# A change to a kernel

A Trainium2 kernel in raw Bass for eight cores. Each change is traced through the code before it is run; then its result is given, and at the end why.

## The inputs

From the reference program:

~~~python
kernel_name = 'mk_prb_d2_jaxref_1024_3c4736'
~~~

The reference program's inputs, by name, type and shape, before any split over the cores:

~~~text
L0_attn_x: float32 [8, 2048, 1024]
L0_attn_gamma: float32 [1024]
L0_attn_w_q: float32 [1024, 128]
L0_attn_w_kv: float32 [1024, 256]
L0_attn_w_out: float32 [128, 1024]
L0_ffn_Wr: float32 [1024, 8]
L0_ffn_br: float32 [8]
L0_ffn_W1: float32 [8, 1024, 4096]
L0_ffn_b1: float32 [8, 4096]
L0_ffn_W2: float32 [8, 4096, 1024]
L0_ffn_b2: float32 [8, 1024]
L1_attn_W_Q: float32 [32, 1024, 32]
L1_attn_W_K: float32 [32, 1024, 32]
L1_attn_W_V: float32 [2048, 1024, 1]
L1_attn_W_O: float32 [2048, 1, 1024]
L1_attn_b_Q: float32 [32, 32]
L1_attn_b_K: float32 [32, 32]
L1_attn_b_V: float32 [2048, 1]
L1_attn_virtual_k: float32 [16, 32, 32]
L1_attn_virtual_v: float32 [16, 2048, 1]
L1_ffn_W1: float32 [4096, 1024]
L1_ffn_b1: float32 [4096]
L1_ffn_W2: float32 [1024, 4096]
L1_ffn_b2: float32 [1024]
~~~

## The kernel

This version passes the check below. Parts that the changes do not touch are left out, as marked.

~~~python
import numpy as np
import ml_dtypes
from contextlib import ExitStack
import concourse.bass as bass
import concourse.mybir as mybir
from concourse.bass_utils import run_bass_kernel_spmd
F32 = mybir.dt.float32
BF16 = mybir.dt.bfloat16
I32 = mybir.dt.int32
U8 = mybir.dt.uint8
AX = mybir.AxisListType.X
OP = mybir.AluOpType
ACT = mybir.ActivationFunctionType
D = 1024
DT = 8
VKV = 16
ROT_BASE = 10000.0
EXP_SHIFT = -20.0
QSC = 0.25
L1QSC = 32.0 ** -0.5
bfdt = ml_dtypes.bfloat16
SLOTS = 128
# ... lines 23 to 29 stand in the diff
    c["ident16"] = np.eye(128, dtype=np.float32).astype(bfdt)
    c["ones_row_bf"] = np.ones((1, 128), dtype=np.float32).astype(bfdt)
    pos = np.arange(T, dtype=np.float64)
    freq = ROT_BASE ** (np.arange(16, dtype=np.float64) / 16.0)
    ang = pos[None, :] / freq[(np.arange(128) % 16)][:, None]
# ... lines 35 to 42 left out
    c["pflip"] = pf.astype(bfdt)
# ... lines 44 to 58 left out
CSHAPES = dict(ident32=(128, 128, F32), ident16=(128, 128, BF16),
               ones_row_bf=(1, 128, BF16),
               pflip=(128, 128, BF16),
# ... lines 62 to 65 left out
T = 2048
NT = T // 128
NCH = T // 512
def build():
    nc = bass.Bass("TRN2", target_bir_lowering=False)
    dt = nc.dram_tensor
    x_in = dt("x", [T, D], F32, kind="ExternalInput").ap()
# ... lines 73 to 84 left out
    wvf1 = dt("L1_WV", [D, 2048], F32, kind="ExternalInput").ap()
# ... lines 86 to 101 left out
    o_out = dt("o", [T, D], F32, kind="ExternalOutput").ap()
    xn_rows = dt("xn_rows", [T, D], BF16, kind="Internal").ap()
    xs = dt("xs", [NTILE * SLOTS, D], BF16, kind="Internal").ap()
    ys = dt("ys", [NTILE * SLOTS, D], F32, kind="Internal").ap()
    q_sc = dt("q_sc", [8, 128, T], BF16, kind="Internal").ap()
    k_sc = dt("k_sc", [8, 128, T + VKV], BF16, kind="Internal").ap()
# ... lines 108 to 114 left out
    def sbl(st, name, shape, ty, **kw):
        count[0] += 1
        return st.enter_context(nc.sbuf_tensor(f"{name}_{count[0]}", list(shape), ty, **kw))
    live_sems = []
    def sem(name):
        live_sems.append(nc.alloc_semaphore(name=name))
        return live_sems[-1]
# ... lines 122 to 126 left out
    xnT = sbl(st_xn, "xnT", (128, DT, T), BF16, side="right")
    acc = sbl(st_acc, "acc", (128, NT, D), F32, side="right")
    consts = {nm: sbl(es, "s_" + nm, (p_, f_), ty) for nm, (p_, f_, ty) in CSHAPES.items()}
# ... lines 130 to 132 left out
    gate = sbl(es, "gate", (128, NT), F32)
    slot_i = sbl(es, "slot_i", (128, NT), I32)
# ... lines 135 to 145 left out
    PS = [pA[:, 0:512], pA[:, 512:1024], pB[:, 0:512], pB[:, 512:1024],
          pC[:, 0:512], pC[:, 512:1024], pD[:, 0:512], pD[:, 512:1024]]
    PSB = [p.bitcast(BF16) for p in PS]
    ident32, ident16 = consts["ident32"], consts["ident16"]
    ones_row_bf, ones_row_f32 = consts["ones_row_bf"], consts["ones_sq_f32"][0:1, :]
    def phase_setup(d_x):
# ... lines 152 to 154 left out
        with ExitStack() as st:
# ... lines 156 to 165 left out
            with nc.Block() as block:
                @block.sync
                def _(sp):
                    for nm in CSHAPES:
                        sp.dma_start(out=consts[nm][:], in_=ci[nm]).then_inc(d_const, 16)
                    for g in range(4):
                        sp.dma_start(out=acc[:, 4 * g:4 * g + 4, :],
                                     in_=x_in.rearrange("(i p) d -> p i d", p=128)[:, 4 * g:4 * g + 4, :]
                                     ).then_inc(d_x[g], 16)
                    sp.wait_ge(d_const, 16 * len(CSHAPES))
# ... lines 176 to 190 left out
                def _(pe):
                    pe.wait_ge(d_const, 16 * len(CSHAPES))
                    pe.wait_ge(d_par, 16 * 7)
                    for k, (src, dst, p_) in enumerate(todo):
                        if k >= 2:
                            pe.wait_ge(v_ev, k - 1)
                        pe.matmul(PS[k % 2][:, 0:p_], lhsT=src, rhs=ident32[0:p_, 0:p_],
                                  start=True, stop=True).then_inc(p_tr, 1)
                @block.vector
                def _(dve):
                    for k, (src, dst, p_) in enumerate(todo):
                        dve.wait_ge(p_tr, k + 1)
                        dve.tensor_copy(dst, PS[k % 2][:, 0:p_]).then_inc(v_ev, 1)
                    dve.wait_ge(d_par, 16 * 7)
                    dve.wait_ge(v_ev, len(todo))
                    for a in range(DT):
                        dve.tensor_scalar(out=wqkv_b[:, a, 0:128], in0=wqf[:, a, 0:128],
                                          scalar1=gamma_c[:, a:a + 1], scalar2=QSC,
                                          op0=OP.mult, op1=OP.mult)
# ... lines 210 to 225 stand in the diff
            std = sbl(st, "ln_std", (128, NT), F32)
            rstd = sbl(st, "ln_rstd", (128, NT), F32)
            nmr = sbl(st, "ln_nmr", (128, NT), F32)
            s_col = sbl(st, "ln_scol", (128, NT), F32)
# ... lines 230 to 259 stand in the diff
                        act.wait_ge(v_var, g + 1)
                        act.activation(std[:, 4 * g:4 * g + 4], vare[:, 4 * g:4 * g + 4],
                                       ACT.Sqrt).then_inc(a_sd, 1)
                        act.wait_ge(v_rs, g + 1)
# ... lines 264 to 289 stand in the diff
                            dve.drain()
                            for i in range(4 * g, 4 * g + 4):
                                dve.bn_aggr(mv[:, i, :], stats[:, i % 4, :, :].rearrange("p a b -> p (a b)"))
                            dve.drain()
                            dve.tensor_scalar(out=vare[:, 4 * g:4 * g + 4], in0=mv[:, 4 * g:4 * g + 4, 1],
                                              scalar1=1e-5, scalar2=None, op0=OP.add).then_inc(v_var, 1)
                        if g >= 1:
                            for i in range(4 * g - 4, 4 * g):
                                dve.wait_ge(p_xt, i + 1)
                                dve.tensor_copy(xnT[:, :, i * 128:(i + 1) * 128],
                                                PSB[i % 4].rearrange("p (a t) -> p a t", a=DT)
                                                ).then_inc(v_xt, 1)
                        if g < 4:
                            dve.wait_ge(a_sd, g + 1)
                            dve.reciprocal(rstd[:, 4 * g:4 * g + 4], std[:, 4 * g:4 * g + 4])
                            dve.drain()
# ... lines 306 to 321 stand in the diff
                        pe.wait_ge(a_xn, i + 1)
                        if i >= 4:
                            pe.wait_ge(v_xt, i - 3)
                        for a in range(DT):
                            ins = pe.transpose(PSB[i % 4][:, a * 128:(a + 1) * 128],
                                               xnb[:, i % 4, a * 128:(a + 1) * 128], ident16[:])
                        ins.then_inc(p_xt, 1)
    def tern_src(k):
        return (w1_1 if k < 16 else w2_1)[:, (k % 16) * 2048:(k % 16 + 1) * 2048]
    def tern_dst(k):
        return (w1t_sc if k < 16 else w2t_sc)[:, (k % 16) * 2048:(k % 16 + 1) * 2048]
    def phase_l0_state(s_tok, qT, q_tok, M_b, M_c, redc):
        d_bd, v_one, d_z, v_z = sem("st_dbd"), sem("st_one"), sem("st_dz"), sem("st_vz")
        d_t, a_ab = [sem("st_dt0"), sem("st_dt1")], sem("st_aab")
        p_q, a_q, v_kv, p_st, p_tr, a_tr = (sem("st_pq"), sem("st_aq"), sem("st_vkv"), sem("st_pst"),
                                            sem("st_ptr"), sem("st_atr"))
        with ExitStack() as st:
# ... lines 339 to 342 left out
            wbuf = sbl(st, "wbuf", (128, 2, 2048), F32)
            wabs = sbl(st, "wabs", (128, 2048), BF16)
            zrow = sbl(st, "zrow", (128, D), BF16)
            with nc.Block() as block:
                @block.sync
                def _(sp):
                    sp.dma_start(out=bdmask[:], in_=bdmask_in).then_inc(d_bd, 16)
                    for k in range(TERN_A):
                        if k >= 2:
                            sp.wait_ge(a_ab, k - 1)
                        sp.dma_start(out=wbuf[:, k % 2, :], in_=tern_src(k)).then_inc(d_t[k % 2], 16)
# ... lines 354 to 361 left out
                def _(pe):
                    def project(i):
                        if i >= 2:
                            pe.wait_ge(a_q, i - 1)
                        for a in range(DT):
                            ins = pe.matmul(PS[5 + i % 2][:, 0:384], lhsT=xnT[:, a, i * 128:(i + 1) * 128],
# ... lines 368 to 395 left out
                def _(act):
                    act.wait_ge(v_one, 1)
                    for i in range(NT + 1):
                        if i < NT:
# ... lines 400 to 404 left out
                            act.activation(q_tok[:, i, :], ps[:, 0:128], ACT.Copy,
                                           scale=s_tok[:, i:i + 1]).then_inc(a_q, 1)
# ... lines 407 to 417 left out
                def _(dve):
                    dve.memset(vx[:, :, :, 16:17], 1.0).then_inc(v_one, 1)
                    dve.memset(zrow[:], 0.0).then_inc(v_z, 1)
                    for i in range(NT):
# ... lines 422 to 424 left out
                        for hf in range(2):
                            ins = dve.tensor_tensor(
# ... lines 427 to 447 left out
        d_wo, d_y, g_x = sem("o_dwo"), sem("o_dy"), sem("o_gx")
        d_t, a_ab, v_rd, p_rd = [sem("o_dt0"), sem("o_dt1")], sem("o_aab"), sem("o_vrd"), sem("o_prd")
# ... lines 450 to 464 left out
                def _(sp):
                    for k in range(TERN_A, 32):
                        j = k - TERN_A
                        if j >= 2:
                            sp.wait_ge(a_ab, j - 1)
                        sp.dma_start(out=wbuf[:, j % 2, :], in_=tern_src(k)).then_inc(d_t[j % 2], 16)
                @block.gpsimd
                def _(pool):
                    pool.dma_start(out=wo_b[:], in_=wo0).then_inc(d_wo, 16)
                    for i in range(NT):
                        pool.wait_ge(a_y, i + 1)
                        pool.tensor_tensor(out=acc[:, i, :], in0=acc[:, i, :], in1=yat[:, i % 2, :],
                                           op=OP.add).then_inc(g_x, 1)
                        pool.wait_ge(g_x, i + 1)
                        pool.dma_start(out=o_out[i * 128:(i + 1) * 128, :], in_=acc[:, i, :]).then_inc(d_y, 16)
                    pool.wait_ge(d_y, 16 * NT)
# ... lines 481 to 575 left out
    def phase_route():
        d_rc, d_xr = sem("r_dc"), sem("r_dxr")
        d_sc = [sem(f"r_dsc{j}") for j in range(4)]
        p_lg, v_df, a_ex, v_oh, p_rk, v_sl, v_tb = (sem("r_plg"), sem("r_vdf"), sem("r_aex"), sem("r_voh"),
                                                    sem("r_prk"), sem("r_vsl"), sem("r_vtb"))
        with ExitStack() as st:
# ... lines 582 to 606 left out
            with nc.Block() as block:
                @block.sync
                def _(sp):
                    for nm in RSHAPES:
                        sp.dma_start(out=rc[nm][:], in_=ci[nm]).then_inc(d_rc, 16)
                    sp.dma_start(out=xn_tok[:], in_=xn_rows.rearrange("(i p) d -> p i d", p=128)
                                 ).then_inc(d_xr, 16)
# ... lines 614 to 636 left out
                def _(act):
                    act.wait_ge(v_df, 1)
                    act.activation(ex[:], df[:], ACT.Exp).then_inc(a_ex, 1)
                @block.vector
                def _(dve):
# ... lines 642 to 694 left out
                    dve.drain()
                    dve.tensor_reduce(et[:, 1:NTILE + 1], past[:], AX, OP.add)
                    dve.drain()
                    dve.tensor_scalar(out=et[:, 1:NTILE + 1], in0=et[:, 1:NTILE + 1], scalar1=7.0, scalar2=None,
                                      op0=OP.min)
                    dve.drain()
                    dve.tensor_tensor(out=ch[:], in0=et[:, 1:NTILE + 1], in1=et[:, 0:NTILE], op=OP.not_equal)
                    dve.drain()
# ... lines 703 to 705 left out
                    dve.drain()
                    dve.tensor_tensor(out=at[:], in0=at[:], in1=ch[:], op=OP.add)
                    dve.drain()
# ... lines 709 to 711 left out
                    dve.tensor_scalar(out=etab_i[0:1, 2, :], in0=et[0:1, 1:NTILE + 1], scalar1=16384.0, scalar2=None,
                                      op0=OP.mult).then_inc(v_tb, 1)
                @block.gpsimd
                def _(pool):
                    pool.wait_ge(d_xr, 16)
                    pool.wait_ge(v_sl, 1)
                    for i in range(NT):
                        if i >= 4:
                            pool.wait_ge(d_sc[i % 4], 16 * (i // 4))
                        pool.indirect_dma_start(
                            out=xs[:, :], out_offset=bass.IndirectOffsetOnAxis(ap=slot_i[:, i:i + 1], axis=0),
                            in_=xn_tok[:, i, :], in_offset=None).then_inc(d_sc[i % 4], 16)
                    for j in range(4):
                        pool.wait_ge(d_sc[j], 16 * NT // 4)
    def turn_piece(dve, k, j, wbuf, tbuf, tlow, d_t, d_ts, v_tt):
        dve.wait_ge(d_t[j % 2], 16 * (j // 2 + 1))
        if j >= 1:
            dve.wait_ge(v_tt, j)
        dve.tensor_scalar(out=tlow[:], in0=wbuf[:, j % 2, :], scalar1=thr[:, k // 16, 1:2], scalar2=None, op0=OP.is_lt)
        if j >= 2:
            dve.wait_ge(d_ts[j % 2], 16 * (j // 2))
        dve.drain()
        dve.scalar_tensor_tensor(out=tbuf[:, j % 2, :], in0=wbuf[:, j % 2, :], scalar=thr[:, k // 16, 0:1],
                                 in1=tlow[:], op0=OP.is_gt, op1=OP.subtract).then_inc(v_tt, 1)
    def phase_moe():
        d_w1 = [sem(f"m_dw1{c}") for c in range(8)]
        d_w2 = [sem(f"m_dw2{c}") for c in range(8)]
        d_b2, d_b1, d_xs = [[sem(f"m_{n}{s}") for s in range(2)] for n in ("db2", "db1", "dxs")]
        d_y = [sem("m_dy0"), sem("m_dy1")]
        p_x, v_x, p_1, a_1, p_2, v_y = sem("m_px"), sem("m_vx"), sem("m_p1"), sem("m_a1"), sem("m_p2"), sem("m_vy")
# ... lines 742 to 748 stand in the diff
            tlow = sbl(st, "tlow", (128, 2048), BF16)
            W1b = sbl(st, "W1b", (128, 8, DT, 512), BF16)
            W2b = sbl(st, "W2b", (128, 8, 4, D), BF16)
            xr = sbl(st, "xr", (128, 2, D), BF16)
            xsT = sbl(st, "xsT", (128, 2, DT, SLOTS), BF16)
            h = sbl(st, "h", (128, NH, 4, SLOTS), BF16)
            b1t = sbl(st, "b1t", (128, 2, 32), F32)
            b2t = sbl(st, "b2t", (1, 2, D), BF16)
            yst = sbl(st, "yst", (128, 2, D), F32)
            with nc.Block() as block:
# ... lines 759 to 798 left out
                def _(sp):
                    for t in range(-1, NTILE + 1):
                        n = t + 1
                        if n < NTILE:
# ... lines 803 to 808 left out
                            with sp.register(f"b1_at{n}") as br:
                                sp.reg_load(br, etab_i[0:1, 2, n:n + 1])
                                b1_at = sp.snap(br, donate=True, min_val=0, max_val=7 * 16384, out_of_modulus=4)
                                sp.dma_start(out=b1t[:, n % 2, :], in_=b1_0[bass.ds(b1_at, 16384)].bitcast(F32)
                                             .rearrange("(p f) -> p f", p=128)).then_inc(d_b1[n % 2], 16)
                        for j in pieces(t):
                            if j >= 2:
                                sp.wait_ge(v_tt, j - 1)
                            sp.dma_start(out=wbuf[:, j % 2, :], in_=tern_src(j)).then_inc(d_t[j % 2], 16)
                            if j >= 1:
# ... lines 819 to 825 stand in the diff
                            y = t - 1
                            sp.wait_ge(v_y, 2 * (y + 1))
                            sp.dma_start(out=ys[y * SLOTS:(y + 1) * SLOTS, :], in_=yst[:, y % 2, :]
# ... lines 829 to 835 stand in the diff
                        pe.wait_ge(d_xs[t % 2], 16 * (t // 2 + 1))
                        if t >= 1:
                            pe.wait_ge(v_x, t)
                        for a in range(DT):
                            ins = pe.transpose(PSB[3][:, a * 128:(a + 1) * 128],
                                               xr[:, t % 2, a * 128:(a + 1) * 128], ident16[:])
                        ins.then_inc(p_x, 1)
                    def first(u):
# ... lines 844 to 849 left out
                        for f in range(4):
                            for a in range(DT):
                                ins = pe.matmul(PS[u % 3][:, f * SLOTS:(f + 1) * SLOTS],
                                                lhsT=W1b[:, c, a, f * 128:(f + 1) * 128],
                                                rhs=xsT[:, t % 2, a, :], start=(a == 0), stop=(a == DT - 1))
                        ins.then_inc(p_1, 1)
                    def second(w):
# ... lines 857 to 863 left out
                        for dch in range(2):
# ... lines 865 to 868 left out
                            for f in range(4):
                                ins = pe.matmul(ps, lhsT=h[:, w % NH, f, :],
                                                rhs=W2b[:, c, f, dch * 512:(dch + 1) * 512],
                                                start=False, stop=(c == 7 and f == 3))
                            ins.then_inc(p_2, 1)
# ... lines 874 to 883 left out
                def _(act):
                    for u in range(8 * NTILE):
                        t, c = u // 8, u % 8
                        if c == 0:
                            act.wait_ge(d_b1[t % 2], 16 * (t // 2 + 1))
                        if u >= NH:
                            act.wait_ge(p_2, 2 * (u - NH) + 2)
                        act.wait_ge(p_1, u + 1)
                        for f in range(4):
                            ins = act.activation(h[:, u % NH, f, :], PS[u % 3][:, f * SLOTS:(f + 1) * SLOTS],
                                                 ACT.Relu, bias=b1t[:, t % 2, 4 * c + f:4 * c + f + 1])
                        ins.then_inc(a_1, 1)
                @block.vector
                def _(dve):
                    def take(t):
                        dve.wait_ge(p_x, t + 1)
                        if t >= 2:
                            dve.wait_ge(p_1, 8 * (t - 1))
                        dve.tensor_copy(xsT[:, t % 2, :, :], PSB[3].rearrange("p (a s) -> p a s", a=DT)
                                        ).then_inc(v_x, 1)
                    take(0)
                    for t in range(NTILE + 1):
                        if t + 1 < NTILE:
                            take(t + 1)
                        for j in pieces(t):
                            turn_piece(dve, j, j, wbuf, tbuf, tlow, d_t, d_ts, v_tt)
                        if t < 1:
                            continue
                        y = t - 1
                        for k in range(2):
                            dve.wait_ge(p_2, 16 * y + 14 + k + 1)
                            if y >= 2 and k == 0:
# ... lines 916 to 933 stand in the diff
            Wk = sbl(st, "Wk", (128, DT, D), BF16)
            bqs = sbl(st, "bqs", (128, 8), F32)
# ... lines 936 to 988 stand in the diff
                            for a in range(DT):
                                ins = pe.matmul(PS[p % 4], lhsT=(Wk if which else Wq)[:, a, a2 * 128:(a2 + 1) * 128],
# ... lines 991 to 1008 stand in the diff
                        if which == 0:
                            act.activation(qb[:, p % 4, :], PS[p % 4], ACT.Identity, bias=bqs[:, a2:a2 + 1],
                                           scale=L1QSC).then_inc(a_ev, 1)
# ... lines 1012 to 1038 stand in the diff
        with nc.Block() as block:
            @block.gpsimd
            def _(pool):
                pool.wait_ge(v_one, 1)
                pool.dma_start(out=v_ext[0:VKV, NT, :, 0:64],
                               in_=vv1_in.rearrange("v (h r) -> v h r", h=32)).then_inc(d_vv, 16)
                pool.wait_ge(d_vv, 16)
            @block.sync
            def _(sp):
                for half in range(2):
                    for kvt in range(NT):
                        sp.wait_ge(a_ev, 2 * (half * NT + kvt) + 2)
                        sp.dma_start(out=v_sc[4 * half:4 * half + 4, :, kvt, :].rearrange("g p m -> p g m"),
                                     in_=v_ext[:, kvt, 16 * half:16 * half + 16, :]
                                     .rearrange("p (g h) m -> p g (h m)", g=4)).then_inc(d_vs, 16)
                sp.wait_ge(d_vv, 16)
                sp.dma_start(out=v_sc[:, :, NT, :].rearrange("g p m -> p g m"),
                             in_=v_ext[:, NT, :, :].rearrange("p (g h) m -> p g (h m)", g=8)).then_inc(d_vs, 16)
                sp.wait_ge(d_vs, 16 * (2 * NT + 1))
# ... lines 1058 to 1074 left out
            def _(dve):
                dve.memset(v_ext[:, NT, :, :], 0.0)
                dve.drain()
                dve.memset(v_ext[:, :, :, 64:65], 1.0).then_inc(v_one, 1)
            @block.scalar
            def _(act):
                act.wait_ge(v_one, 1)
                for half in range(2):
                    for kvt in range(NT):
                        for hc2 in range(2):
                            g = (half * NT + kvt) * 2 + hc2
                            hc = half * 2 + hc2
                            act.wait_ge(p_v, g + 1)
                            act.copy(v_ext[:, kvt, hc * 8:(hc + 1) * 8, 0:64],
                                     PS[4 + g % 4].rearrange("p (h r) -> p h r", h=8)).then_inc(a_ev, 1)
    def phase_l1_mix():
# ... lines 1091 to 1126 left out
        with ExitStack() as st:
# ... lines 1128 to 1143 left out
            SC = [pA, pB]
            FB = [pD[:, 0:512], pD[:, 512:1024]]
# ... lines 1146 to 1149 left out
            with nc.Block() as block:
# ... lines 1151 to 1351 left out
                def _(dve):
                    def take_values(c, pair):
# ... lines 1354 to 1364 left out
                        if pair == 15:
# ... lines 1366 to 1370 left out
                            dve.drain()
                            dve.tensor_copy(recMb[:], denM[:]).then_inc(v_rc, 1)
                    def scale_values(c, h):
                        dve.wait_ge(p_rb, 32 * c + h + 1)
                        z_ = zT[64 * (h % 2):64 * (h % 2) + 64, c % 2, h // 2, :]
                        dve.tensor_tensor(out=z_, in0=z_, in1=CB[h % 2][0:64, :], op=OP.mult).then_inc(v_zn, 1)
# ... lines 1377 to 1381 left out
                    def mask(s):
# ... lines 1383 to 1386 left out
                        for k, rows, col, q0, nq, mk in segs:
                            e_ = expT[0:rows, s % 2, :, col:col + min(nq, 128 - mk)]
                            m_ = s_mask[0:rows, mk:min(mk + nq, 128)]
                            ins = dve.tensor_tensor(
                                out=e_, in0=e_, in1=m_.rearrange("p (o n) -> p o n", o=1)
                                .broadcast_to([rows, 2, min(nq, 128 - mk)]), op=OP.mult)
                        if segs:
                            ins.then_inc(v_m, 1)
# ... lines 1395 to 1408 left out
                                scale_values(c, h)
                    for k in range(8):
                        take_out(8 * (NCH - 1) + k, LB[k])
    with es:
        d_x0 = [sem(f"d_x{j}") for j in range(4)]
# ... lines 1414 to 1420 stand in the diff
            M_c = sbl(st_l0, "M_c", (1, 136), BF16)
            redc = sbl(st_l0, "redc", (128, 34), F32)
            phase_l0_state(s_tok, qT, q_tok, M_b, M_c, redc)
            phase_l0_out(qT, q_tok, M_b, M_c, redc)
        st_acc.close()
        phase_route()
        st_xn.close()
        st_w0.close()
# ... lines 1429 to 1446 stand in the diff
        phase_l1_mix()
        st_xn2.close()
    return nc
def flat(a):
    return np.ascontiguousarray(a, dtype=np.float32).reshape(-1)
def host_inputs(inputs, T=2048):
    f32 = np.float32
    c = host_constants(T)
# ... lines 1455 to 1458 left out
    WV = np.ascontiguousarray(inputs["L1_attn_W_V"][:, :, 0].T)
# ... lines 1460 to 1502 left out
def kernel(**inputs):
    T = 2048
# ... lines 1505 to 1509 left out
~~~

## The check

Each version is built for the chip and then run in the instruction-level simulator with its race detector on. The run must end, and the outputs must be finite and agree with the reference within bounds. A version can fail by a data race, a semaphore race, a deadlock, NaN or inf, wrong values, a read of memory that it has not written, or a refusal by the build. The simulator fills memory that was never written with NaN and refuses most reads of bytes that still belong to an earlier tile. The race detector takes semaphore waits and drains, with what follows from them, as order. Queue order serves between TensorE's matmuls and transposes, except in the row-tile case below; on another engine it does not order a compute instruction's write after an earlier compute instruction's read, whatever the distance. It also counts as data races, when nothing orders them, two engines on one PSUM bank and 32-partition quadrant, reads included; two matmuls from different row tiles of one tiling mode into one bank and quadrant; and two Pool instructions in which different Q7 cores both read or both write the same 16 partitions, the cores being counted from each operand's start partition. A wait on an engine's compute instruction covers its earlier compute instructions. Most reads of SBUF or PSUM bytes last written under another tensor's name are refused, padding included.

## Change 1, to the kernel above

~~~diff
--- before.py
+++ after.py
@@ -23,7 +23,6 @@
 WBYTES = 128 * 4096 * 4
 NTILE = 2048 // SLOTS + 7
 TERN_A = 10
-TERN_M = 24
 def host_constants(T):
     c = {}
     c["ident32"] = np.eye(128, dtype=np.float32)
@@ -210,16 +209,13 @@
                         dve.tensor_scalar(out=wqkv_b[:, a, 128:384], in0=wqf[:, a, 128:384],
                                           scalar1=gamma_c[:, a:a + 1], scalar2=None, op0=OP.mult)
                     dve.tensor_copy(wr_b[:], wrtmp[:]).then_inc(v_dr, 1)
-    def phase_layernorm(tag, src, first, s_tok, d_x):
-        d_y = [sem(f"{tag}d_y{j}") for j in range(4)]
-        d_st = [sem(f"{tag}d_st{j}") for j in range(4)]
-        v_acc, v_var, a_sd, v_rs = sem(tag + "v_acc"), sem(tag + "v_var"), sem(tag + "a_sd"), sem(tag + "v_rs")
-        a_xn, p_xt, v_xt = sem(tag + "a_xn"), sem(tag + "p_xt"), sem(tag + "v_xt")
-        v_si = sem(tag + "v_si")
-        srcv = src.rearrange("(i p) d -> p i d", p=128)
+    def phase_layernorm(s_tok, d_x):
+        d_st = [sem(f"n0d_st{j}") for j in range(4)]
+        v_var, a_sd, v_rs = sem("n0v_var"), sem("n0a_sd"), sem("n0v_rs")
+        a_xn, p_xt, v_xt = sem("n0a_xn"), sem("n0p_xt"), sem("n0v_xt")
+        v_si = sem("n0v_si")
         with ExitStack() as st:
             xnb = sbl(st, "ln_xnb", (128, 4, D), BF16)
-            yg = sbl(st, "ln_yg", (128, 4, D if not first else 2), F32)
             stats = sbl(st, "ln_stats", (128, 4, 2, 6), F32)
             mv = sbl(st, "ln_mv", (128, NT, 2), F32)
             vare = sbl(st, "ln_vare", (128, NT), F32)
@@ -230,30 +226,12 @@
             with nc.Block() as block:
                 @block.sync
                 def _(sp):
-                    for g in range(0 if first else 4):
-                        sp.dma_start(out=acc[:, 4 * g:4 * g + 4, :], in_=srcv[:, 4 * g:4 * g + 4, :]
-                                     ).then_inc(d_x[g], 16)
                     for i in range(NT):
-                        if first:
-                            sp.wait_ge(a_xn, i + 1)
-                            sp.dma_start(out=xn_rows[i * 128:(i + 1) * 128, :], in_=xnb[:, i % 4, :]
-                                         ).then_inc(d_st[i % 4], 16)
-                        else:
-                            sp.wait_ge(v_acc, i + 1)
-                            sp.dma_start(out=o_out[i * 128:(i + 1) * 128, :], in_=acc[:, i, :]
-                                         ).then_inc(d_st[i % 4], 16)
+                        sp.wait_ge(a_xn, i + 1)
+                        sp.dma_start(out=xn_rows[i * 128:(i + 1) * 128, :], in_=xnb[:, i % 4, :]
+                                     ).then_inc(d_st[i % 4], 16)
                     for j in range(4):
                         sp.wait_ge(d_st[j], 16 * NT // 4)
-                if not first:
-                    @block.gpsimd
-                    def _(pool):
-                        for i in range(NT):
-                            if i >= 4:
-                                pool.wait_ge(v_acc, i - 3)
-                            pool.indirect_dma_start(
-                                out=yg[:, i % 4, :], out_offset=None, in_=ys[:, :],
-                                in_offset=bass.IndirectOffsetOnAxis(ap=slot_i[:, i:i + 1], axis=0)
-                                ).then_inc(d_y[i % 4], 16)
                 @block.scalar
                 def _(act):
                     for g in range(4):
@@ -264,26 +242,16 @@
                         for i in range(4 * g, 4 * g + 4):
                             if i >= 4:
                                 act.wait_ge(p_xt, i - 3)
-                                if first:
-                                    act.wait_ge(d_st[i % 4], 16 * (i // 4))
+                                act.wait_ge(d_st[i % 4], 16 * (i // 4))
                             act.activation(xnb[:, i % 4, :], acc[:, i, :], ACT.Identity,
                                            bias=nmr[:, i:i + 1], scale=rstd[:, i:i + 1]).then_inc(a_xn, 1)
-                    if first:
-                        act.wait_ge(v_si, 1)
-                        act.activation(s_tok[:], s_col[:], ACT.Sqrt)
+                    act.wait_ge(v_si, 1)
+                    act.activation(s_tok[:], s_col[:], ACT.Sqrt)
                 @block.vector
                 def _(dve):
                     for g in range(5):
                         if g < 4:
                             dve.wait_ge(d_x[g], 16)
-                            for i in range(4 * g, 4 * g + 4):
-                                if not first:
-                                    dve.wait_ge(d_y[i % 4], 16 * (i // 4 + 1))
-                                    dve.scalar_tensor_tensor(out=acc[:, i, :], in0=yg[:, i % 4, :],
-                                                             scalar=gate[:, i:i + 1], in1=acc[:, i, :],
-                                                             op0=OP.mult, op1=OP.add).then_inc(v_acc, 1)
-                            if not first:
-                                dve.wait_ge(v_acc, 4 * g + 4)
                             for i in range(4 * g, 4 * g + 4):
                                 for hf in range(2):
                                     dve.bn_stats(stats[:, i % 4, hf, :], acc[:, i, hf * 512:(hf + 1) * 512])
@@ -306,16 +274,15 @@
                             dve.scalar_tensor_tensor(out=nmr[:, 4 * g:4 * g + 4], in0=mv[:, 4 * g:4 * g + 4, 0],
                                                      scalar=-1.0, in1=rstd[:, 4 * g:4 * g + 4],
                                                      op0=OP.mult, op1=OP.mult).then_inc(v_rs, 1)
-                    if first:
-                        dve.wait_ge(v_var, 4)
-                        dve.reciprocal(s_col[:], vare[:])
-                        dve.drain()
-                        dve.tensor_tensor(out=s_col[:], in0=s_col[:], in1=mv[:, :, 1], op=OP.mult)
-                        dve.drain()
-                        dve.tensor_scalar(out=s_col[:], in0=s_col[:], scalar1=9.765625e-28,
-                                          scalar2=None, op0=OP.max)
-                        dve.drain()
-                        dve.reciprocal(s_col[:], s_col[:]).then_inc(v_si, 1)
+                    dve.wait_ge(v_var, 4)
+                    dve.reciprocal(s_col[:], vare[:])
+                    dve.drain()
+                    dve.tensor_tensor(out=s_col[:], in0=s_col[:], in1=mv[:, :, 1], op=OP.mult)
+                    dve.drain()
+                    dve.tensor_scalar(out=s_col[:], in0=s_col[:], scalar1=9.765625e-28,
+                                      scalar2=None, op0=OP.max)
+                    dve.drain()
+                    dve.reciprocal(s_col[:], s_col[:]).then_inc(v_si, 1)
                 @block.tensor
                 def _(pe):
                     for i in range(NT):
@@ -742,7 +709,7 @@
         d_t, d_ts, v_tt = [sem("m_dt0"), sem("m_dt1")], [sem("m_dts0"), sem("m_dts1")], sem("m_vtt")
         NH = 10
         def pieces(t):
-            return range(TERN_M * max(0, t - NTILE + 5) // 6, TERN_M * max(0, t - NTILE + 6) // 6)
+            return range(32 * max(0, t - NTILE + 6) // 7, 32 * max(0, t - NTILE + 7) // 7)
         with ExitStack() as st:
             wbuf = sbl(st, "wbuf", (128, 2, 2048), F32)
             tbuf = sbl(st, "tbuf", (128, 2, 2048), BF16)
@@ -819,7 +786,7 @@
                                 sp.wait_ge(v_tt, j)
                                 sp.dma_start(out=tern_dst(j - 1), in_=tbuf[:, (j - 1) % 2, :]
                                              ).then_inc(d_ts[(j - 1) % 2], 16)
-                            if j == TERN_M - 1:
+                            if j == 32 - 1:
                                 sp.wait_ge(v_tt, j + 1)
                                 sp.dma_start(out=tern_dst(j), in_=tbuf[:, j % 2, :]).then_inc(d_ts[j % 2], 16)
                         if t >= 1:
@@ -829,7 +796,7 @@
                                          ).then_inc(d_y[y % 2], 16)
                     for s in range(2):
                         sp.wait_ge(d_y[s], 16 * ((NTILE + 1 - s) // 2))
-                        sp.wait_ge(d_ts[s], 16 * ((TERN_M + 1 - s) // 2))
+                        sp.wait_ge(d_ts[s], 16 * ((32 + 1 - s) // 2))
                 @block.tensor
                 def _(pe):
                     def turn(t):
@@ -916,18 +883,30 @@
                                 dve.wait_ge(d_y[y % 2], 16 * (y // 2))
                             dve.tensor_copy(yst[:, y % 2, k * 512:(k + 1) * 512], PS[4 + 2 * (y % 2) + k]
                                             ).then_inc(v_y, 1)
-    def phase_l1_qk(WVb, bv_r, wbuf, tbuf, tlow):
+    def phase_l1_norm_qk(WVb, bv_r):
+        d_x, d_y, d_st = [[sem(f"k_{n}{j}") for j in range(m)] for n, m in (("dx", 4), ("dy", 4), ("dst", 4))]
+        v_acc, v_var, a_sd, v_rs = sem("k_vacc"), sem("k_vvar"), sem("k_asd"), sem("k_vrs")
+        a_xn, p_xt, a_xt = sem("k_axn"), sem("k_pxt"), sem("k_axt")
         d_sc, d_wq, d_wk, d_vk, d_qk, d_vs = (sem("k_dsc"), sem("k_dwq"), sem("k_dwk"), sem("k_dvk"),
                                             [sem(f"k_dqk{j}") for j in range(4)],
                                             sem("k_dvs"))
         d_bv, d_wv = sem("v_dbv"), [sem("v_dw0"), sem("v_dw1")]
         v_bq, p_pq, a_ev, p_fl, v_ro = sem("k_vbq"), sem("k_pq"), sem("k_ev"), sem("k_fl"), sem("k_ro")
-        d_t, d_ts, v_tt = [sem("k_dt0"), sem("k_dt1")], [sem("k_dts0"), sem("k_dts1")], sem("k_vtt")
-        NP = 32 - TERN_M
-        items = [(w_, a2_, c_) for w_ in range(2) for a2_ in range(8) for c_ in range(NCH)]
+        items = [(c_, w_, a2_) for c_ in range(NCH) for w_ in range(2) for a2_ in range(8)]
         nit = len(items)
+        outv = o_out.rearrange("(i p) d -> p i d", p=128)
+        wv_r = wvf1.rearrange("(a p) m -> p a m", p=128)
         with ExitStack() as st:
-            rotT = sbl(st, "rotT", (128, 4, T), BF16)
+            accr = sbl(st, "accr", (128, 8, D), F32)
+            yg = sbl(st, "yg", (128, 4, D), F32)
+            xnb = sbl(st, "xnb", (128, 2, D), BF16)
+            stats = sbl(st, "stats", (128, 4, 2, 6), F32)
+            mv = sbl(st, "mv", (128, NT, 2), F32)
+            vare = sbl(st, "vare", (128, NT), F32)
+            std = sbl(st, "std", (128, NT), F32)
+            rstd = sbl(st, "rstd", (128, NT), F32)
+            nmr = sbl(st, "nmr", (128, NT), F32)
+            rotT = sbl(st, "rotT", (128, 4, 4, 512), BF16)
             vkT = sbl(st, "vkT", (128, 8, VKV), BF16)
             sincos = sbl(st, "sincos", (128, 2, T), BF16)
             Wq = sbl(st, "Wq", (128, DT, D), BF16)
@@ -936,53 +915,84 @@
             qb = sbl(st, "qb", (128, 4, 512), BF16)
             rt1 = sbl(st, "rt1", (128, 2, 512), BF16)
             rt2 = sbl(st, "rt2", (128, 2, 512), BF16)
-            wv_r = wvf1.rearrange("(a p) m -> p a m", p=128)
             with nc.Block() as block:
                 @block.gpsimd
                 def _(pool):
+                    def gather(c):
+                        for i in range(4 * c, 4 * c + 4):
+                            if i >= 4:
+                                pool.wait_ge(v_acc, i - 3)
+                            pool.indirect_dma_start(
+                                out=yg[:, i % 4, :], out_offset=None, in_=ys[:, :],
+                                in_offset=bass.IndirectOffsetOnAxis(ap=slot_i[:, i:i + 1], axis=0)
+                                ).then_inc(d_y[i % 4], 16)
+                    gather(0)
                     pool.dma_start(out=Wq[:], in_=wqf1.rearrange("(a p) m -> p a m", p=128)).then_inc(d_wq, 16)
                     pool.dma_start(out=sincos[:, 0, :], in_=sin_in).then_inc(d_sc, 16)
                     pool.dma_start(out=sincos[:, 1, :], in_=cos_in).then_inc(d_sc, 16)
+                    gather(1)
                     pool.dma_start(out=Wk[:], in_=wkf1.rearrange("(a p) m -> p a m", p=128)).then_inc(d_wk, 16)
                     pool.dma_start(out=vkT[:], in_=vk1.rearrange("(a p) m -> p a m", p=128),
                                    allow_slow_non_contiguous=True).then_inc(d_vk, 16)
+                    gather(2)
                     pool.dma_start(out=bv_r[:], in_=bv1).then_inc(d_bv, 16)
-                    for half in range(2):
-                        pool.dma_start(out=WVb[:, half, :, :], in_=wv_r[:, :, half * 1024:(half + 1) * 1024]
-                                       ).then_inc(d_wv[half], 16)
+                    pool.dma_start(out=WVb[:, 0, :, :], in_=wv_r[:, :, 0:1024]).then_inc(d_wv[0], 16)
+                    gather(3)
+                    pool.dma_start(out=WVb[:, 1, :, :], in_=wv_r[:, :, 1024:2048]).then_inc(d_wv[1], 16)
                     pool.wait_ge(d_vk, 16)
                     pool.wait_ge(d_bv, 16)
                     for half in range(2):
                         pool.wait_ge(d_wv[half], 16)
                 @block.sync
                 def _(sp):
-                    for j in range(2):
-                        sp.dma_start(out=wbuf[:, j, :], in_=tern_src(TERN_M + j)).then_inc(d_t[j], 16)
-                    sp.wait_ge(d_vk, 16)
-                    sp.dma_start(out=k_sc[:, :, T:T + VKV].rearrange("g p m -> p g m"), in_=vkT[:],
-                                 allow_slow_non_contiguous=True).then_inc(d_vs, 16)
-                    for g in range(16):
-                        sp.wait_ge(v_ro, 4 * (g + 1))
-                        dst = q_sc[g, :, :] if g < 8 else k_sc[g - 8, :, 0:T]
-                        sp.dma_start(out=dst, in_=rotT[:, g % 4, :]).then_inc(d_qk[g % 4], 16)
-                        for j in range(NP):
-                            if 4 * g <= 7 * j + 6 < 4 * g + 4:
-                                sp.wait_ge(v_tt, j + 1)
-                                sp.dma_start(out=tern_dst(TERN_M + j), in_=tbuf[:, j % 2, :]
-                                             ).then_inc(d_ts[j % 2], 16)
-                                if j + 2 < NP:
-                                    sp.dma_start(out=wbuf[:, j % 2, :], in_=tern_src(TERN_M + j + 2)
-                                                 ).then_inc(d_t[j % 2], 16)
-                    for j in range(2):
-                        sp.wait_ge(d_ts[j], 16 * ((NP + 1 - j) // 2))
+                    def load_rows(c):
+                        for j in range(4 if c >= 2 else 0):
+                            sp.wait_ge(d_st[j], 16 * (c - 1))
+                        if c >= 2:
+                            sp.wait_ge(a_xn, 4 * (c - 1))
+                        sp.dma_start(out=accr[:, 4 * (c % 2):4 * (c % 2) + 4, :], in_=outv[:, 4 * c:4 * c + 4, :]
+                                     ).then_inc(d_x[c], 16)
+                    load_rows(0)
+                    load_rows(1)
+                    for c in range(NCH + 1):
+                        if c < NCH:
+                            for i in range(4 * c, 4 * c + 4):
+                                sp.wait_ge(v_acc, i + 1)
+                                sp.dma_start(out=o_out[i * 128:(i + 1) * 128, :], in_=accr[:, i % 8, :]
+                                             ).then_inc(d_st[i % 4], 16)
+                        if c == 0:
+                            sp.wait_ge(d_vk, 16)
+                            sp.dma_start(out=k_sc[:, :, T:T + VKV].rearrange("g p m -> p g m"), in_=vkT[:],
+                                         allow_slow_non_contiguous=True).then_inc(d_vs, 16)
+                        for g in range(4 * c - 4, 4 * c) if c >= 1 else ():
+                            sp.wait_ge(v_ro, 4 * (g + 1))
+                            dst = (q_sc if g % 4 < 2 else k_sc)[4 * (g % 2):4 * (g % 2) + 4, :,
+                                                                (c - 1) * 512:c * 512]
+                            sp.dma_start(out=dst.rearrange("g p m -> p g m"), in_=rotT[:, g % 4, :, :]
+                                         ).then_inc(d_qk[g % 4], 16)
+                        if c + 2 < NCH:
+                            load_rows(c + 2)
                     for j in range(4):
                         sp.wait_ge(d_qk[j], 16 * 4)
+                        sp.wait_ge(d_st[j], 16 * NT // 4)
                     sp.wait_ge(d_vs, 16)
                 @block.tensor
                 def _(pe):
+                    def turn(i):
+                        pe.wait_ge(a_xn, i + 1)
+                        if i >= 1:
+                            pe.wait_ge(a_xt, i)
+                        for a in range(DT):
+                            ins = pe.transpose(PSB[7][:, a * 128:(a + 1) * 128],
+                                               xnb[:, i % 2, a * 128:(a + 1) * 128], ident16[:])
+                        ins.then_inc(p_xt, 1)
+                    for i in range(4):
+                        turn(i)
                     for p in range(nit + 2):
                         if p < nit:
-                            which, a2, c = items[p]
+                            c, which, a2 = items[p]
+                            if p % 16 == 0:
+                                pe.wait_ge(a_xt, 4 * (c + 1))
                             pe.wait_ge(d_wk if which else d_wq, 16)
                             if p >= 4:
                                 pe.wait_ge(a_ev, p - 3)
@@ -991,18 +1001,41 @@
                                                 rhs=xnT[:, a, c * 512:(c + 1) * 512],
                                                 start=(a == 0), stop=(a == DT - 1))
                             ins.then_inc(p_pq, 1)
+                            if c + 1 < NCH and p % 16 in (8, 10, 12, 14):
+                                turn(4 * (c + 1) + (p % 16 - 8) // 2)
                         if p >= 2:
                             f = p - 2
                             pe.wait_ge(a_ev, f + 1)
-                            if f >= 4:
-                                pe.wait_ge(v_ro, f - 3)
-                            pe.matmul(PS[4 + f % 4], lhsT=consts["pflip"][:], rhs=qb[:, f % 4, :],
+                            if f >= 3:
+                                pe.wait_ge(v_ro, f - 2)
+                            pe.matmul(PS[4 + f % 3], lhsT=consts["pflip"][:], rhs=qb[:, f % 4, :],
                                       start=True, stop=True).then_inc(p_fl, 1)
                 @block.scalar
                 def _(act):
+                    def root(c):
+                        act.wait_ge(v_var, c + 1)
+                        act.activation(std[:, 4 * c:4 * c + 4], vare[:, 4 * c:4 * c + 4], ACT.Sqrt).then_inc(a_sd, 1)
+                    def normalise(i):
+                        act.wait_ge(v_rs, i // 4 + 1)
+                        if i >= 2:
+                            act.wait_ge(p_xt, i - 1)
+                        act.activation(xnb[:, i % 2, :], accr[:, i % 8, :], ACT.Identity,
+                                       bias=nmr[:, i:i + 1], scale=rstd[:, i:i + 1]).then_inc(a_xn, 1)
+                    def take(i):
+                        act.wait_ge(p_xt, i + 1)
+                        act.copy(xnT[:, :, i * 128:(i + 1) * 128], PSB[7].rearrange("p (a t) -> p a t", a=DT)
+                                 ).then_inc(a_xt, 1)
+                    root(0)
+                    normalise(0)
+                    normalise(1)
+                    for i in range(4):
+                        take(i)
+                        if i + 2 < 4:
+                            normalise(i + 2)
                     act.wait_ge(v_bq, 1)
                     for p in range(nit):
-                        which, a2, c = items[p]
+                        c, which, a2 = items[p]
+                        k = p % 16
                         act.wait_ge(p_pq, p + 1)
                         if p >= 4:
                             act.wait_ge(v_ro, p - 3)
@@ -1012,27 +1045,75 @@
                         else:
                             act.activation(qb[:, p % 4, :], PS[p % 4], ACT.Identity,
                                            bias=bk_c[:, a2:a2 + 1]).then_inc(a_ev, 1)
+                        if c + 1 < NCH:
+                            n = 4 * (c + 1)
+                            if k == 5:
+                                root(c + 1)
+                            if k in (6, 7):
+                                normalise(n + k - 6)
+                            if k in (9, 11, 13, 15):
+                                take(n + (k - 9) // 2)
+                            if k in (9, 11):
+                                normalise(n + 2 + (k - 9) // 2)
                 @block.vector
                 def _(dve):
+                    def combine(i):
+                        dve.wait_ge(d_x[i // 4], 16)
+                        dve.wait_ge(d_y[i % 4], 16 * (i // 4 + 1))
+                        dve.scalar_tensor_tensor(out=accr[:, i % 8, :], in0=yg[:, i % 4, :], scalar=gate[:, i:i + 1],
+                                                 in1=accr[:, i % 8, :], op0=OP.mult, op1=OP.add).then_inc(v_acc, 1)
+                    def measure(i):
+                        dve.wait_ge(v_acc, i + 1)
+                        for hf in range(2):
+                            dve.bn_stats(stats[:, i % 4, hf, :], accr[:, i % 8, hf * 512:(hf + 1) * 512])
+                    def spread(c):
+                        dve.drain()
+                        for i in range(4 * c, 4 * c + 4):
+                            dve.bn_aggr(mv[:, i, :], stats[:, i % 4, :, :].rearrange("p a b -> p (a b)"))
+                        dve.drain()
+                        dve.tensor_scalar(out=vare[:, 4 * c:4 * c + 4], in0=mv[:, 4 * c:4 * c + 4, 1],
+                                          scalar1=1e-5, scalar2=None, op0=OP.add).then_inc(v_var, 1)
+                    def invert(c):
+                        dve.wait_ge(a_sd, c + 1)
+                        dve.reciprocal(rstd[:, 4 * c:4 * c + 4], std[:, 4 * c:4 * c + 4])
+                        dve.drain()
+                        dve.scalar_tensor_tensor(out=nmr[:, 4 * c:4 * c + 4], in0=mv[:, 4 * c:4 * c + 4, 0],
+                                                 scalar=-1.0, in1=rstd[:, 4 * c:4 * c + 4],
+                                                 op0=OP.mult, op1=OP.mult).then_inc(v_rs, 1)
                     dve.tensor_scalar(out=bqs[:], in0=bq_c[:], scalar1=L1QSC, scalar2=None,
                                       op0=OP.mult).then_inc(v_bq, 1)
-                    dve.wait_ge(d_sc, 32)
+                    for i in range(4):
+                        combine(i)
+                        measure(i)
+                    spread(0)
+                    invert(0)
                     for p in range(nit):
-                        which, a2, c = items[p]
-                        g = 8 * which + a2
+                        c, which, a2 = items[p]
+                        k = p % 16
+                        grp = p // 4
                         dve.wait_ge(a_ev, p + 1)
+                        if p == 0:
+                            dve.wait_ge(d_sc, 32)
                         dve.tensor_tensor(out=rt1[:, p % 2, :], in0=qb[:, p % 4, :],
                                           in1=sincos[:, 1, c * 512:(c + 1) * 512], op=OP.mult)
                         dve.wait_ge(p_fl, p + 1)
-                        dve.tensor_tensor(out=rt2[:, p % 2, :], in0=PS[4 + p % 4],
+                        dve.tensor_tensor(out=rt2[:, p % 2, :], in0=PS[4 + p % 3],
                                           in1=sincos[:, 0, c * 512:(c + 1) * 512], op=OP.mult)
-                        if c == 0 and g >= 4:
-                            dve.wait_ge(d_qk[g % 4], 16 * (g // 4))
+                        if p % 4 == 0 and grp >= 4:
+                            dve.wait_ge(d_qk[grp % 4], 16 * (grp // 4))
                         dve.drain()
-                        dve.tensor_tensor(out=rotT[:, g % 4, c * 512:(c + 1) * 512], in0=rt1[:, p % 2, :],
+                        dve.tensor_tensor(out=rotT[:, grp % 4, p % 4, :], in0=rt1[:, p % 2, :],
                                           in1=rt2[:, p % 2, :], op=OP.add).then_inc(v_ro, 1)
-                        if p % 7 == 6 and p // 7 < NP:
-                            turn_piece(dve, TERN_M + p // 7, p // 7, wbuf, tbuf, tlow, d_t, d_ts, v_tt)
+                        if c + 1 < NCH:
+                            n = 4 * (c + 1)
+                            if k < 4:
+                                combine(n + k)
+                            if 1 <= k < 5:
+                                measure(n + k - 1)
+                            if k == 4:
+                                spread(c + 1)
+                            if k == 6:
+                                invert(c + 1)
     def phase_l1_v(WVb, bv_r, v_ext):
         d_vv, d_vs = sem("v_dvv"), sem("v_dvs")
         v_one, p_v, a_ev = sem("v_one"), sem("v_p"), sem("v_ev")
@@ -1414,7 +1495,7 @@
         phase_setup(d_x0)
         with ExitStack() as st_l0:
             s_tok = sbl(st_l0, "s_tok", (128, NT), F32)
-            phase_layernorm("n0", x_in, True, s_tok, d_x0)
+            phase_layernorm(s_tok, d_x0)
             q_tok = sbl(st_l0, "q_tok", (128, NT, 128), BF16)
             qT = sbl(st_l0, "qT", (128, T), BF16)
             M_b = sbl(st_l0, "M_b", (128, 2312), BF16)
@@ -1429,18 +1510,12 @@
         recycle_sems()
         phase_moe()
         recycle_sems()
-        st_acc2, st_xn2 = ExitStack(), ExitStack()
+        st_xn2 = ExitStack()
         xnT = sbl(st_xn2, "xnT", (128, DT, T), BF16, side="right")
-        acc = sbl(st_acc2, "acc", (128, NT, D), F32, side="right")
-        phase_layernorm("n1", o_out, False, None, [sem(f"n1d_x{j}") for j in range(4)])
-        st_acc2.close()
         with ExitStack() as st_l1:
             WVb = sbl(st_l1, "WVb", (128, 2, DT, 1024), BF16)
             bv_r = sbl(st_l1, "bv_r", (1, 2048), BF16)
-            wbuf = sbl(st_l1, "wbuf", (128, 2, 2048), F32)
-            tbuf = sbl(st_l1, "tbuf", (128, 2, 2048), BF16)
-            tlow = sbl(st_l1, "tlow", (128, 2048), BF16)
-            phase_l1_qk(WVb, bv_r, wbuf, tbuf, tlow)
+            phase_l1_norm_qk(WVb, bv_r)
             v_ext = sbl(st_l1, "v_ext", (128, NT + 1, 32, 65), BF16)
             phase_l1_v(WVb, bv_r, v_ext)
         recycle_sems()
~~~

### Trace

1. Hunks in order.
- `TERN_M` is deleted.
- `phase_layernorm` keeps only its first-norm path. `yg`, `d_y` and `v_acc` go, along with the `o_out` load and store.
- `pieces` and the two end conditions in `phase_moe` go from 24 to 32.
- `phase_l1_qk` becomes `phase_l1_norm_qk`. It gains `accr`, `yg`, `xnb`, `stats`, `mv`, `vare`, `std`, `rstd`, `nmr`. `rotT` becomes (128,4,4,512), and items run chunk-major.
- Pool interleaves gathers with weight loads. SP interleaves row loads, row stores and q/k stores.
- PE adds `turn` into bank 7, and flips move to banks 4 to 6.
- ACT adds `root`, `normalise`, `take`. DVE adds `combine`, `measure`, `spread`, `invert`.
- The driver drops `acc`, `wbuf`, `tbuf`, `tlow` from layer 1.

2. First layernorm. The removed waits `d_y`, `v_acc` belonged only to the `not first` branches. The remaining text equals the old `first=True` path: `act.wait_ge(d_st[i % 4], 16 * (i // 4))` stays for i >= 4. Nothing changes on this path.

3. MoE pieces. NTILE = 16 + 7 = 23. At t = 16 the range is 0 to 0. At t = 17 it is 0 to 32//7 = 4. At t = 18 it is 4 to 9. At t = 23 it is 192//7 = 27 to 224//7 = 32. SP runs t = -1 to 23 and DVE t = 0 to 23, so both cover j = 0 to 31. The last store is at `j == 32 - 1`. The end waits are 16*16 for each `d_ts`, and each slot gets 16 stores. This closes. Whether an unprinted line still names `TERN_M` cannot be seen.

4. Space for the new block, per partition:
- `xnT` 32768, `WVb` 32768, `bv_r` 4096, `accr` 32768
- `yg` 16384, `xnb` 4096, stats and columns 576, `rotT` 16384
- `vkT` 256, `sincos` 8192, `Wq`+`Wk` 32768, `bqs` 32, `qb` 4096, `rt1`+`rt2` 4096

The sum is 189280. The MoE phase holds W1b+W2b 131072, wbuf+tbuf+tlow 28672, xr+xsT 8192, h 10240, b1t 256, b2t 4096, yst 8192 = 190720 beside the same `es` tensors, and it fits. The new block is smaller.

5. PSUM. Projections use banks 0 to 3, flips 4 to 6, turns 7. Does flip 3 overwrite bank 4 while DVE reads flip 0? `pe.wait_ge(v_ro, f - 2)` at f = 3 requires v_ro >= 1, which follows the rt2 read and the drain of item 0. For bank 7, `turn(1)` waits a_xt >= 1, after `take(0)`. Both close.

6. Prologue. DVE `combine(0)` waits d_x[0] and d_y[0], then increments v_acc. `measure(0)` waits v_acc >= 1. After four rows `spread(0)` gives v_var = 1. ACT `root(0)` gives a_sd = 1, and `invert(0)` gives v_rs = 1. `normalise(0)` and `normalise(1)` give a_xn = 2, and PE `turn(0)` gives p_xt = 1. `take(0)` gives a_xt = 1, and `normalise(2)` waits p_xt >= 1. After `take(3)`, a_xn = 4 and a_xt = 4. PE enters p = 0 with `pe.wait_ge(a_xt, 4)`, which is met.

7. Pool in the prologue. `gather(1)` row 4 reuses `yg` slot 0 after v_acc >= 1, so combine 0 has read it. v_acc comes from the DVE prologue, independent of Pool's later loads. `load_rows(1)` fills the other half of `accr`. `load_rows(2)` waits d_st[j] >= 16 and a_xn >= 4, both reachable after chunk 0. No stall here.

8. Main loop, c = 0, DVE side. After item k, DVE runs `combine(4+k)` for k < 4, `measure(3+k)` for k = 1 to 4, `spread(1)` at k = 4 and `invert(1)` at k = 6. `invert(1)` stands after item 6's `dve.wait_ge(p_fl, p + 1)`, which is p_fl >= 7.

9. ACT side. At k = 5 `root(1)` waits v_var >= 2, given after DVE item 4. Item 4 needs p_fl >= 5, that is flip 4, issued in PE trip 6. Projection 5 needs only PE trip 5, and PE trip 6 waits a_ev >= 3 for its projection and a_ev >= 5 for flip 4. Both are already given by ACT items 0 to 4, so this passes. At k = 6, after evacuating item 6, `normalise(4)` executes `act.wait_ge(v_rs, i // 4 + 1)`, v_rs >= 2. Only `invert(1)` supplies the second increment.

10. PE side. Is flip 6 issued before PE needs the result of `normalise(4)`? Flip f is issued in trip p = f + 2, so flip 6 belongs to trip 8. Inside trip 8 the order is: projection 8, then `if c + 1 < NCH and p % 16 in (8, 10, 12, 14): turn(4 * (c + 1) + (p % 16 - 8) // 2)`, and only then `if p >= 2:` with the flip. At p = 8 the call is `turn(4)`, whose first line is `pe.wait_ge(a_xn, i + 1)`, a_xn >= 5.

11. Counts at that point. Trips 2 to 7 issued flips 0 to 5, so p_fl = 6. a_xn = 4 from the prologue. v_rs = 1. The waits are:
- PE in `turn(4)` needs a_xn 5, from ACT `normalise(4)`.
- ACT in `normalise(4)` needs v_rs 2, from DVE `invert(1)`.
- DVE in item 6 needs p_fl 7, from PE flip 6, queued behind `turn(4)`.

No other line increments a_xn, v_rs or p_fl. The cycle has three engines, and each stream is in program order. The Trainium skill's "The Big Picture" page gives each engine its own instruction stream, synchronised only through semaphores, so nothing can step round a blocked wait.

12. Could PE's queue let the flip pass? The Trainium skill's TensorE page allows only LDWEIGHTS to be pulled ahead, while MATMULs stay in program order. The increment of p_fl sits on the flip's matmul, so it stays behind.

13. Possible races before that point. `qb` slot p%4 is rewritten after v_ro >= p-3, after both readers of item p-4. `rt1` slot 0 at p = 2 is rewritten after the drain in item 1. `stats` slot 0 at chunk 1 is rewritten after drains following `bn_aggr`. `rotT` needs no reuse wait before group 4. All ordered.

14. Build rules for the new operands: Pool touches no PSUM, ACT reads bank 7 as bf16, and DVE takes one PSUM input per instruction. The q/k store has matching shapes 128 x 4 x 512. Nothing printed suggests a refusal.

15. The three-engine cycle at chunk 0, trip 8 holds on every schedule and is independent of timing. No earlier fault was found in the printed lines. The forecast is that the kernel stops in the new layer-1 phase with PE, ACT and DVE waiting on one another.

Verdict before the run: it deadlocks (chance of passing: 2 in 100).

### Result

The version deadlocked.

~~~text
DeadlockException: Deadlock detected!
simulate(): machine quiescent with 5 timeline(s) still parked — deadlock:
  Core 0: DVE waits for PE, PE waits for ACT, ACT waits for DVE.
  Core 0: DVE is stuck at I-15020 (EventSemaphore, just before kernel.py:1100): k_fl (Sem134) is 6 and must be >= 7. PE I-13800 (Matmult, kernel.py:1011) would add 1, but comes 12 instructions after I-13788, where PE is stuck; 57 more instructions would add to it.
  Core 0: PE is stuck at I-13788 (EventSemaphore, just before kernel.py:986): k_axn (Sem116) is 4 and must be >= 5. ACT I-14679 (Activation, kernel.py:1022) would add 1, but comes 2 instructions after I-14677, where ACT is stuck; 11 more instructions would add to it.
  Core 0: ACT is stuck at I-14677 (EventSemaphore, just before kernel.py:1022): k_vrs (Sem115) is 1 and must be >= 2. DVE I-15027 (TensorScalarPtr, kernel.py:1080) would add 1, but comes 7 instructions after I-15020, where DVE is stuck; 2 more instructions would add to it.
  Core 0: SP is stuck at I-13584 (EventSemaphore, just before kernel.py:971): k_ro (Sem135) is 6 and must be >= 8. DVE I-15023 (TensorTensor, kernel.py:1105) would add 1, but comes 3 instructions after I-15020, where DVE is stuck; 57 more instructions would add to it.
  Core 0: PL is stuck at I-13537 (EventSemaphore, just before kernel.py:925): k_vacc (Sem112) is 8 and must be >= 9. DVE I-15091 (TensorScalarPtr, kernel.py:1063) would add 1, but comes 71 instructions after I-15020, where DVE is stuck; 7 more instructions would add to it.
~~~

## Trying a fix

Steps 9 to 11 found this cycle: DVE's k_fl 6 of 7 is flip 6 behind `turn(4)`, PE's k_axn 4 of 5 is `normalise(4)`, ACT's k_vrs 1 of 2 is `invert(1)`. SP and PL wait on DVE. The repair must run `invert` before item 6; moving only it keeps the other placements.

~~~diff
--- before.py
+++ after.py
@@ -1113,5 +1113,5 @@
                             if k == 4:
                                 spread(c + 1)
-                            if k == 6:
+                            if k == 5:
                                 invert(c + 1)
     def phase_l1_v(WVb, bv_r, v_ext):
~~~

After item 5 DVE needs only flip 5, issued in trip 7, and a_sd from `root(c + 1)`, which ACT runs after its item 5 on the v_var given at DVE item 4. So v_rs arrives before `turn` in trip 8. The later turns wait on takes at k = 9, 11, 13, whose v_ro counts come from flips already issued. No space or count changes. The risk is a race or wrong value that the deadlock hid, since the later phases did not run. Chance of passing: 88 in 100.

The patched version passed the check.

The pass confirms that `invert` at `k == 5` removes the cycle, and the check found no second fault behind it; the patched version was not run on a chip. The patch cures the fault and leaves every other placement as it was, though DVE's wait for `a_sd` now comes one item sooner. "The repair must run `invert` before item 6" is too strong: issuing flip 6 ahead of `turn(4)` would also break the cycle.

## Why change 1 failed

The deciding rule is program order: a wait inserted into one engine's stream holds everything behind it, so none of its producers may need something queued there. That order comes from the code; the Trainium skill's TensorE page adds that matmuls stay in program order.

Before the change, the second norm was a block of its own, `phase_layernorm("n1", ...)`, so no wait before its transposes had a producer that needed a flip queued behind it. A chip would hang too (not run).

The trace in hindsight. The forecast was right, and by the real cause. Steps 9 to 11 decided it, and step 12 rightly closed the question of whether the flip could pass the blocked transpose.

Step 3 left unprinted uses of `TERN_M` open, and step 4 relied on the unprinted `es` tensors being alike. The build went through and the run reached layer 1, which settles both. The slot reuse that step 13 reads from the code also occurs past the stall, where it is first exercised by the patched version, which keeps those lines and passed.

To carry over. When work for the next chunk is inserted into a software-pipelined loop in which a later stage lags by some trips, list for each inserted wait the last item its producers must finish. Then check that every instruction of the waiting engine that this item needs stands before the wait in program order.
